# A change to a kernel

A Trainium2 kernel in Tile for eight cores. Each change is traced through the code before it is run; then its result is given, and at the end why.

## The inputs

From the reference program:

~~~python
kernel_name = 'mk_seq_preln_d1_jaxref_r8_008e20'
~~~

The reference program's inputs, by name, type and shape, before any split over the cores:

~~~text
L0_attn_x: bfloat16 [32, 256, 128]
L0_attn_W_in: bfloat16 [512, 128]
L0_attn_conv_w: bfloat16 [256, 1, 4]
L0_attn_conv_b: bfloat16 [256]
L0_attn_W_gate: bfloat16 [96, 256]
L0_attn_W_delta: bfloat16 [256, 64]
L0_attn_delta_bias: bfloat16 [256]
L0_attn_A_log: bfloat16 [256, 16]
L0_attn_D: bfloat16 [256]
L0_attn_W_out: bfloat16 [128, 256]
L0_ffn_gate_w: bfloat16 [8, 128]
L0_ffn_w_gate: bfloat16 [8, 128, 176]
L0_ffn_w_up: bfloat16 [8, 128, 176]
L0_ffn_w_down: bfloat16 [8, 176, 128]
L0_ffn_sw_gate: bfloat16 [128, 352]
L0_ffn_sw_up: bfloat16 [128, 352]
L0_ffn_sw_down: bfloat16 [352, 128]
~~~

## The kernel

This version passes the check below.

~~~python
import numpy as np
import ml_dtypes
import concourse.bass as bass
from concourse import mybir
from concourse.kernels.custom_comms.mesh import tile_mesh_allgather_device
ALU = mybir.AluOpType
AF = mybir.ActivationFunctionType
BF = mybir.dt.bfloat16
F32 = mybir.dt.float32
AX = mybir.AxisListType.X
CORES = ("core_a", "core_b", "hbm")
GROUPS = [list(range(8))]
H2 = 2
NG = 2
S = 16
E = 8
FE = 176
NF = E * FE
NSH = 352
def input_shard_spec():
    return {"L0_attn_x": (CORES, None, None)}
def kernel(tc, ins, outs):
    nc = tc.nc
    out = outs[0][:, :, :]
    V, G, A, PE, SP = nc.vector, nc.gpsimd, nc.scalar, nc.tensor, nc.sync
    I = {k[3:]: v[(slice(None),) * len(v.shape)] for k, v in ins.items()}
    x_d = I["attn_x"]
    cst = np.zeros((128, 192), np.float32)
    cst[:, :128] = np.eye(128)
    cst[:, 128:] = np.tile(np.eye(64), (2, 1))
    cst_d = nc.inline_tensor(cst.astype(ml_dtypes.bfloat16), name="cst")
    with (
        tc.tile_pool(name="w", bufs=1) as wp,
        tc.tile_pool(name="act", bufs=1) as ap,
        tc.tile_pool(name="rot", bufs=2) as rp,
        tc.tile_pool(name="dr", bufs=1, space=bass.MemoryType.DRAM) as dp,
        tc.tile_pool(name="psx", bufs=2, space=bass.MemoryType.PSUM) as px,
        tc.tile_pool(name="psm", bufs=3, space=bass.MemoryType.PSUM) as pm,
        tc.tile_pool(name="psy", bufs=1, space=bass.MemoryType.PSUM) as py,
    ):
        def mm_bank(name, dt=F32, cols=512):
            return pm.tile([128, cols], dt, name=name, tag="mm")
        xt = [wp.tile([128, 4, 128], BF, name=f"x{g}") for g in range(NG)]
        xgd = x_d.rearrange("n (t b) d -> (n t) (b d)", b=4)
        cs = wp.tile([128, 192], BF, name="cs")
        ident = cs[:, :128]
        win = wp.tile([128, 4, 128], BF, name="win")
        cw = wp.tile([128, 2, 4], BF, name="cw")
        wg_ = wp.tile([96, 256], BF, name="wgate")
        wd_ = wp.tile([128, 2, 64], BF, name="wdelta")
        cols = wp.tile([128, 3, 2], BF, name="cols")
        alog = wp.tile([128, 2, S], BF, name="alog")
        wo_ = wp.tile([128, 256], BF, name="wout")
        gw_ = wp.tile([8, 128], BF, name="gw")
        SP.dma_start(out=xt[0][:].rearrange("p b d -> p (b d)"), in_=xgd[:128])
        A.dma_start(out=cs[:], in_=cst_d[:, :])
        SP.dma_start(out=win[:], in_=I["attn_W_in"].rearrange("(a p) d -> p a d", p=128))
        A.dma_start(out=cw[:], in_=I["attn_conv_w"].rearrange("(a p) o k -> p a (o k)", p=128))
        SP.dma_start(out=alog[:], in_=I["attn_A_log"].rearrange("(a p) s -> p a s", p=128))
        SP.dma_start(out=xt[1][:].rearrange("p b d -> p (b d)"), in_=xgd[128:])
        SP.dma_start(out=wg_[:], in_=I["attn_W_gate"])
        SP.dma_start(out=wd_[:], in_=I["attn_W_delta"].rearrange("(a p) r -> p a r", p=128))
        SP.dma_start(out=gw_[:], in_=I["ffn_gate_w"])
        SP.dma_start(out=wo_[:], in_=I["attn_W_out"])
        for i, nm_ in enumerate(("attn_conv_b", "attn_delta_bias", "attn_D")):
            G.dma_start(out=cols[:, i], in_=I[nm_].rearrange("(a p) -> p a", p=128))
        xr = wp.tile([128, 4, 2, 128], BF, name="xr")
        wg = wp.tile([128, 14 * 128], BF, name="wg")
        wu = wp.tile([128, 14 * 128], BF, name="wu")
        wdn = wp.tile([128, 14, 128], BF, name="wdn")
        def load_late():
            SP.dma_start(out=xr[:].rearrange("p n c d -> p n (c d)"), in_=x_d.rearrange("n (t c) d -> t n (c d)", c=2))
            SP.dma_start(out=wu[:, :NF].rearrange("d (e f) -> d e f", e=E),
                         in_=I["ffn_w_up"].rearrange("e d f -> d e f"))
            SP.dma_start(out=wu[:, NF:NF + NSH], in_=I["ffn_sw_up"])
            for j in range(11):
                for e, z in segs[j]:
                    if z is not None:
                        lo = max(128 * j, e * FE)
                        hi = min(128 * j + 128, (e + 1) * FE)
                        SP.dma_start(out=wuz[:, z, lo - 128 * j:hi - 128 * j],
                                     in_=I["ffn_w_up"][e, :, lo - e * FE:hi - e * FE])
            SP.dma_start(out=wg[:, :NF].rearrange("d (e f) -> d e f", e=E),
                         in_=I["ffn_w_gate"].rearrange("e d f -> d e f"))
            SP.dma_start(out=wg[:, NF:NF + NSH], in_=I["ffn_sw_gate"])
            SP.dma_start(out=wdn[:, :11, :], in_=I["ffn_w_down"].rearrange("e f d -> (e f) d")
                         .rearrange("(j p) d -> p j d", p=128))
            SP.dma_start(out=wdn[:, 11:13, :], in_=I["ffn_sw_down"][:256].rearrange("(j p) d -> p j d", p=128))
            SP.dma_start(out=wdn[:96, 13, :], in_=I["ffn_sw_down"][256:])
        xnT = [ap.tile([128, 2, 259], BF, name=f"xnT{g}") for g in range(NG)]
        u = [ap.tile([128, 2, 2, 256], BF, name=f"u{g}") for g in range(NG)]
        so = [ap.tile([128, 2, 2, 256], BF, name=f"so{g}") for g in range(NG)]
        dl = [ap.tile([128, 2, 2, 256], BF, name=f"dl{g}") for g in range(NG)]
        du = [ap.tile([128, 2, 2, 256], BF, name=f"du{g}") for g in range(NG)]
        duT = [ap.tile([128, 4, 2, 128], BF, name=f"duT{g}") for g in range(NG)]
        dgb = [ap.tile([128, 4, S, 64], BF, name=f"dgb{g}") for g in range(NG)]
        cbc = [ap.tile([128, 2, S, 256], BF, name=f"cbc{g}") for g in range(NG)]
        yg = [ap.tile([128, 2, 256], BF, name=f"yg{n}") for n in range(4)]
        NFB = 20
        fb = [ap.tile([128, 2, 2, 256], BF, name=f"fb{i}") for i in range(NFB)]
        bT = [ap.tile([128, 4, S], BF, name=f"bT{g}") for g in range(NG)]
        npow = wp.tile([128, 4], F32, name="npow")
        colf = wp.tile([128, 3, 2], F32, name="colf")
        wint = wp.tile([128, 4, 256], BF, name="wint")
        wot = wp.tile([128, 2, 128], BF, name="wot")
        wbc = wp.tile([128, 2, 32], BF, name="wbc")
        wz = wp.tile([128, 2, 256], BF, name="wz")
        nega = wp.tile([128, 2, S], F32, name="nega")
        ddiag = wp.tile([128, 2, 128], BF, name="ddiag")
        def ln_stats(src, nb):
            st = rp.tile([128, nb, 6], F32, name="st")
            mv = rp.tile([128, nb, 2], F32, name="mv")
            for b in range(nb):
                V.bn_stats(out=st[:, b, :], in_=src[:, b, :])
            for b in range(nb):
                V.bn_aggr(out=mv[:, b, :], in_=st[:, b, :])
            ve = rp.tile([128, nb], F32, name="ve")
            V.tensor_scalar(out=ve[:], in0=mv[:, :, 1], scalar1=1e-5, scalar2=None, op0=ALU.add)
            rs = rp.tile([128, nb], F32, name="rs")
            G.tensor_tensor(out=rs[:], in0=ve[:], in1=npow[:, :nb], op=ALU.pow)
            return mv, rs
        def normalise(dst, src, mv, rs, nb, eng):
            if eng is A:
                nm = rp.tile([128, nb], F32, name="nm")
                V.scalar_tensor_tensor(out=nm[:], in0=mv[:, :, 0], scalar=-1.0, in1=rs[:], op0=ALU.mult, op1=ALU.mult)
            for b in range(nb):
                if eng is A:
                    A.activation(dst[:, b, :], src[:, b, :], AF.Identity, scale=rs[:, b:b + 1], bias=nm[:, b:b + 1])
                else:
                    V.tensor_scalar(out=dst[:, b, :], in0=src[:, b, :], scalar1=mv[:, b, 0:1], scalar2=rs[:, b:b + 1],
                                    op0=ALU.subtract, op1=ALU.mult)
        wout = wp.tile([128, 2, 128], BF, name="woutT")
        gwc = wp.tile([128, 2, 8], BF, name="gwc")
        wog = wp.tile([128, 2, 2, 8], BF, name="wog")
        xrT = wp.tile([128, 4, 2, 128], BF, name="xrT")
        segs = []
        nsplit = 0
        for j in range(11):
            e0 = (128 * j) // FE
            e1 = (128 * j + 127) // FE
            if e0 == e1:
                segs.append([(e0, None)])
            else:
                segs.append([(e0, nsplit), (e1, nsplit + 1)])
                nsplit += 2
        wuz = wp.tile([128, nsplit, 128], BF, name="wuz")
        gh = wp.tile([8, 2, 128], BF, name="gh")
        def prep_router_rows():
            gs = wp.tile([8, 1], F32, name="gs")
            V.tensor_reduce(out=gs[:], in_=gw_[:], axis=AX, op=ALU.add)
            V.tensor_scalar(out=gs[:], in0=gs[:], scalar1=1.0 / 128, scalar2=None, op0=ALU.mult)
            gf = wp.tile([8, 128], F32, name="gf")
            V.tensor_scalar(out=gf[:], in0=gw_[:], scalar1=gs[:], scalar2=None, op0=ALU.subtract)
            V.tensor_copy(out=gh[:, 0, :], in_=gf[:])
            V.tensor_tensor(out=gh[:, 1, :], in0=gf[:], in1=gh[:, 0, :], op=ALU.subtract)
        def prep_router_T():
            pt = bank("pd", "pt1", BF)
            for i in range(2):
                PE.transpose(pt[:, 256 + 8 * i:264 + 8 * i], gh[:, i, :], ident[:8, :8])
            for a in range(2):
                PE.transpose(pt[:, a * 128:(a + 1) * 128], wo_[:, a * 128:(a + 1) * 128], ident)
            return pt
        def prep_router_evac(pt):
            V.tensor_copy(out=gwc[:], in_=pt[:, 256:272].rearrange("p (i e) -> p i e", i=2))
            V.tensor_copy(out=wout[:], in_=pt[:, :256].rearrange("p (a h) -> p a h", a=2))
        def prep_router():
            ptr = prep_router_T()
            yield
            prep_router_evac(ptr)
        def prep_late():
            pw = mm_bank("pw")
            for a in range(2):
                for i in range(2):
                    PE.matmul(pw[:, a * 8:a * 8 + 8], wo_[:, a * 128:(a + 1) * 128], gwc[:, i, :], start=(i == 0), stop=(i == 1))
            yield
            for a in range(2):
                V.tensor_copy(out=wog[:, a, 0, :], in_=pw[:, a * 8:a * 8 + 8])
            for a in range(2):
                V.tensor_tensor(out=wog[:, a, 1, :], in0=pw[:, a * 8:a * 8 + 8], in1=wog[:, a, 0, :], op=ALU.subtract)
            for n in range(4):
                px_ = mm_bank("pxr", BF, 1024)
                for c in range(2):
                    PE.transpose(px_[:, c * 128:(c + 1) * 128], xr[:, n, c, :], ident)
                A.copy(xrT[:, n].rearrange("p c t -> p (c t)"), px_[:, :256])
                yield
        def spread_b(eng, g, s0, s1, bs=range(4)):
            n = s1 - s0
            for b in bs:
                eng.tensor_tensor(out=dgb[g][:, b, s0:s1],
                                  in0=cs[:, 128:].unsqueeze(1).broadcast_to([128, n, 64]),
                                  in1=bT[g][:, b, s0:s1].unsqueeze(2).broadcast_to([128, n, 64]), op=ALU.mult)
        def quarter(t, b):
            return t.rearrange("p q (t b) -> p b (q t)", b=4)[:, b, :]
        zero = wp.tile([128, 512], BF, name="zero")
        def bank(tag, name, dt=F32):
            pool, bufs = {"mm": (pm, 3), "x": (px, 2), "y": (py, 2), "pd": (py, 1)}[tag]
            return pool.tile([128, 512 if dt is F32 else 1024], dt, name=name, tag=tag, bufs=bufs)
        after_start = []
        def input_stage():
            V.memset(zero[:], 0.0)
            V.memset(npow[:], -0.5)
            wps = bank("pd", "warm")
            def warm(n):
                for _ in range(n):
                    PE.matmul(wps[:], zero[:, :128], zero[:], start=True, stop=True)
            warm(9)
            G.memset(xnT[0][:, :, 0:3], 0.0)
            G.memset(xnT[1][:, :, 0:3], 0.0)
            for i in range(8):
                G.memset(fb[i][:, :, :, 0:1], 0.0)
            G.memset(wg[:, NF + NSH:], 0.0)
            G.memset(wu[:, NF + NSH:], 0.0)
            G.memset(wdn[96:, 13, :], 0.0)
            A.activation(nega[:], alog[:], AF.Exp)
            dmy = rp.tile([128, 1], F32, name="dmy")
            A.activation(dmy[:], zero[:, 0:1], AF.Silu)
            cwf = rp.tile([128, 2, 4], F32, name="cwf")
            dg = []
            for a in range(2):
                d_ = rp.tile([128, 2, 256], BF, name="ch", bufs=6)
                dg.append(d_[:].rearrange("p s (x h) -> p (s x) h", x=2))
            def wint_diag(a):
                for k in range(4):
                    V.tensor_scalar(out=dg[a][:, k, :], in0=ident, scalar1=cwf[:, a, k:k + 1], scalar2=None, op0=ALU.mult)
            def wint_mm(a):
                ps = bank("mm", "ps_wint")
                PE.matmul(ps[:], win[:, a, :], dg[a].rearrange("p k h -> p (k h)"), start=True, stop=True)
                return ps[:].rearrange("p (k h) -> p k h", k=4)
            tp = bank("y", "tpx", BF)
            def to_hidden_mm(g, xn):
                for b in range(4):
                    PE.transpose(tp[:, 512 * g + b * 128:512 * g + (b + 1) * 128], xn[:, b, :], ident)
            def to_hidden_evac(g, eng, b0, b1):
                eng(xnT[g][:, :, 3:].rearrange("p q (t b) -> p q b t", b=4)[:, :, b0:b1],
                    tp[:, 512 * g:512 * g + 512].rearrange("p (b q t) -> p q b t", b=4, q=2)[:, :, b0:b1])
            mv0, rs0 = ln_stats(xt[0], 4)
            V.tensor_copy(out=cwf[:], in_=cw[:])
            wint_diag(0)
            G.tensor_copy(out=colf[:], in_=cols[:])
            G.tensor_scalar(out=nega[:], in0=nega[:], scalar1=-1.0, scalar2=0.0, op0=ALU.mult, op1=ALU.add)
            pt2 = bank("y", "pt2", BF)
            for a in range(2):
                PE.transpose(pt2[:, 512 + a * 128:512 + (a + 1) * 128], win[:, 2 + a, :], ident)
            pw0 = wint_mm(0)
            A.copy(wint[:, :, 0:128], pw0)
            for a in range(2):
                PE.transpose(pt2[:64, a * 128:(a + 1) * 128], wd_[:, a, :], ident)
            for a in range(2):
                PE.transpose(pt2[:, 256 + a * 96:256 + a * 96 + 96], wg_[:, a * 128:(a + 1) * 128], ident[:96, :96])
            wdt = wp.tile([64, 256], BF, name="wdt")
            A.copy(wdt[:], pt2[:64, :256])
            xn0 = rp.tile([128, 2, 256], BF, name="hs", bufs=5)[:].rearrange("p s (x h) -> p (s x) h", x=2)
            normalise(xn0, xt[0], mv0, rs0, 4, V)
            to_hidden_mm(0, xn0)
            to_hidden_evac(0, A.copy, 0, 2)
            to_hidden_evac(0, A.copy, 2, 4)
            psd = bank("mm", "psd")
            for a in range(2):
                PE.matmul(psd[:, a * 256:(a + 1) * 256], wg_[:64, a * 128:(a + 1) * 128], wdt[:], start=True, stop=True)
            wint_diag(1)
            pw1 = wint_mm(1)
            A.copy(wint[:, :, 128:256], pw1)
            mv1, rs1 = ln_stats(xt[1], 4)
            G.memset(wuz[:], 0.0)
            for i in range(8, NFB):
                G.memset(fb[i][:, :, :, 0:1], 0.0)
            conv(0, 0, "x")
            conv_act(0, 0)
            V.tensor_copy(out=wot[:], in_=pt2[:, 512:768].rearrange("p (a h) -> p a h", a=2))
            V.tensor_copy(out=wbc[:], in_=pt2[:, 256:448].rearrange("p (a h) -> p a h", a=2)[:, :, 64:96])
            V.tensor_copy(out=wz[:], in_=psd[:].rearrange("p (a h) -> p a h", a=2))
            conv(0, 1, "x")
            conv_act(0, 1)
            xn1 = rp.tile([128, 2, 256], BF, name="hs", bufs=5)[:].rearrange("p s (x h) -> p (s x) h", x=2)
            normalise(xn1, xt[1], mv1, rs1, 4, V)
            delta(0, "x")
            pc = c_mm(0)
            pb = b_mm(0)
            for a in range(2):
                V.tensor_scalar(out=ddiag[:, a, :], in0=ident, scalar1=colf[:, 2, a:a + 1], scalar2=None, op0=ALU.mult)
            prep_router_rows()
            softplus(0)
            delta_u(0, 0)
            transpose_du(0, 0, "pd", evac=False)
            to_hidden_mm(1, xn1)
            b_evac(0, pb)
            spread_b(V, 0, 0, 2)
            transpose_evac(0, 0)
            c_evac(0, pc)
            spread_b(G, 0, 2, 4)
            spread_b(G, 0, 6, 10)
            after_start.append(lambda: to_hidden_evac(1, V.tensor_copy, 0, 4))
            load_late()
        pus = {}
        def conv(g, a, tag, ks=range(4)):
            if (g, a) not in pus:
                pus[g, a] = bank(tag, "pu")
            pu = pus[g, a]
            for k in ks:
                PE.matmul(pu[:], wint[:, k, a * 128:(a + 1) * 128], xnT[g][:, :, k:k + 256],
                          start=(k == 0), stop=(k == 3))
        def conv_act(g, a):
            A.activation(u[g][:, a].rearrange("p q t -> p (q t)"), pus.pop((g, a))[:], AF.Silu, bias=colf[:, 0, a:a + 1])
        pzs = {}
        def delta(g, tag, ms=(0, 1)):
            for m in ms:
                pz = bank(tag, "pz")
                for a in range(2):
                    PE.matmul(pz[:], wz[:, a, m * 128:(m + 1) * 128], u[g][:, a].rearrange("p q t -> p (q t)"),
                              start=(a == 0), stop=(a == 1))
                pzs[g, m] = pz
        def delta_u(g, m):
            V.tensor_tensor(out=du[g][:, m], in0=dl[g][:, m], in1=u[g][:, m], op=ALU.mult)
        def softplus(g, ms=(0, 1)):
            for m in ms:
                A.activation(dl[g][:, m].rearrange("p q t -> p (q t)"), pzs[g, m][:], AF.Softplus, bias=colf[:, 1, m:m + 1])
        def c_mm(g):
            pc = bank("mm", "pc")
            for a in range(2):
                PE.matmul(pc[:S, :], wbc[:, a, 16:32], u[g][:, a].rearrange("p q t -> p (q t)"), start=(a == 0), stop=(a == 1))
            return pc
        def b_mm(g):
            pb = bank("mm", "pb")
            for b in range(4):
                for a in range(2):
                    PE.matmul(pb[:, b * S:(b + 1) * S], quarter(u[g][:, a], b), wbc[:, a, :16],
                              start=(a == 0), stop=(a == 1))
            return pb
        def b_evac(g, pb):
            V.tensor_copy(out=bT[g][:], in_=pb[:, :64].rearrange("p (b s) -> p b s", b=4))
        def c_evac(g, pc):
            csb = rp.tile([S, 2, 256], BF, name="csb")
            (V.tensor_copy if g == 0 else A.copy)(csb[:], pc[:S, :].rearrange("p (q t) -> p q t", q=2))
            cdr = dp.tile([2, S, 256], BF, name=f"cdr{g}")
            SP.dma_start(out=cdr[:, :, :].rearrange("q s t -> s q t"), in_=csb[:])
            for i in range(4):
                for q in range(2):
                    SP.dma_start(out=cbc[g][:, q, 4 * i:4 * i + 4],
                                 in_=cdr[q, 4 * i:4 * i + 4].unsqueeze(0).broadcast_to([128, 4, 256]))
        def outgate(g, tags=("mm", "mm")):
            for a in range(2):
                po = bank(tags[a], "po")
                PE.matmul(po[:], wot[:, a, :], xnT[g][:, :, 3:], start=True, stop=True)
                A.activation(so[g][:, a].rearrange("p q t -> p (q t)"), po[:], AF.Silu)
        tds = {}
        def transpose_du(g, a, tag, evac=True):
            td = bank(tag, "td", BF)
            for b in range(4):
                PE.transpose(td[:, b * 128:(b + 1) * 128], quarter(du[g][:, a], b), ident)
            tds[g, a] = td
            if evac:
                transpose_evac(g, a)
        def transpose_evac(g, a):
            td = tds.pop((g, a))
            V.tensor_copy(out=duT[g][:, :, a, :], in_=td[:, :512].rearrange("p (b h) -> p b h", b=4))
        def first_group():
            spread_b(V, 0, 4, 6)
            yield
            after_start[0]()
            delta_u(0, 1)
            yield
            transpose_du(0, 1, "pd")
            yield
            for s0 in (10, 12, 14):
                spread_b(G, 0, s0, s0 + 2)
                yield
                yield
            yield from prep_router()
        def second_group():
            for a in range(2):
                for i in range(4):
                    conv(1, a, "mm", (i,))
                    yield
            yield
            yield
            conv_act(1, 0)
            conv_act(1, 1)
            outgate(0, ("mm", "pd"))
            yield
            delta(1, "mm", (0,))
            yield
            delta(1, "mm", (1,))
            outgate(1, ("mm", "pd"))
            softplus(1)
            hold[0] = False
            yield
            pb = b_mm(1)
            yield
            b_evac(1, pb)
            yield
            todo = [(V, s0, b0) for s0 in (0, 2) for b0 in (0, 2)] + [(G, s0, b0) for s0 in range(4, 16, 2) for b0 in (0, 2)]
            def piece(i):
                e, s0, b0 = todo[i]
                spread_b(e, 1, s0, s0 + 2, (b0, b0 + 1))
            for i in (4, 5, 6):
                piece(i)
                yield
            pc = c_mm(1)
            piece(7)
            yield
            c_evac(1, pc)
            piece(8)
            yield
            for m in range(2):
                delta_u(1, m)
                piece(9 + 3 * m)
                yield
                transpose_du(1, m, "mm", evac=False)
                piece(2 * m)
                piece(10 + 3 * m)
                yield
                transpose_evac(1, m)
                piece(2 * m + 1)
                piece(11 + 3 * m)
                yield
            piece(15)
        hold = [True]
        fs = {}
        ORDER = [[(a, sp) for blk in range(2) for a in range(2) for sp in range(4 * blk, 4 * blk + 4)],
                 [(a, sp) for a in range(2) for sp in range(8)]]
        def exps(g):
            for i, (a, sp) in enumerate(ORDER[g]):
                f = fb[(16 * g + i) % NFB]
                fs[g, a, sp] = f
                for s in range(2):
                    q = slice(0, 1) if g == 0 and i in SPLIT else slice(0, 2)
                    A.activation(f[:, q, s, 1:], dl[g][:, a, q, 1:], AF.Exp,
                                 scale=nega[:, a, 2 * sp + s:2 * sp + s + 1])
                    yield
                if g == 0 and i == 7:
                    yield from exps_rest(SPLIT[:1])
            done[g] = True
        def exps_rest(units):
            for i, (a, sp) in enumerate(ORDER[0]):
                if i in units:
                    for s in range(2):
                        A.activation(fs[0, a, sp][:, 1, s, 1:], dl[0][:, a, 1, 1:], AF.Exp,
                                     scale=nega[:, a, 2 * sp + s:2 * sp + s + 1])
                        yield
        SPLIT = (0, 11, 12, 13, 14, 15)
        done = [False, False]
        chunks = [(n, a, sp) for n in range(4) for a, sp in ORDER[n // 2]]
        K = len(chunks)
        xbs, chs, yps = {}, {}, {}
        def emit_x(k):
            n, a, sp = chunks[k]
            g, q = divmod(n, 2)
            xb = px.tile([128, 2, 256], F32, name="xb", tag="x")
            for _ in range(0 if k < 12 else 1 if k < 23 else 2 if k < 41 else 0):
                PE.matmul(xb[:].rearrange("p s t -> p (s t)"), ident, zero[:], start=True, stop=True)
            for b in range(4):
                PE.matmul(xb[:].rearrange("p s (t b) -> p s b t", b=4)[:, :, b, :], duT[g][64 * q:64 * q + 64, b, a, :],
                          dgb[g][64 * q:64 * q + 64, b, 2 * sp:2 * sp + 2, :], start=True, stop=True)
            xbs[k] = xb
        def emit_scan(k):
            n, a, sp = chunks[k]
            g, q = divmod(n, 2)
            hs = rp.tile([128, 2, 256], BF, name="hs", bufs=5)
            V.tensor_tensor_scan(out=hs[:].rearrange("p s t -> p (s t)"),
                                 data0=fs[g, a, sp][:, q].rearrange("p s t -> p (s t)"),
                                 data1=xbs.pop(k)[:].rearrange("p s t -> p (s t)"),
                                 initial=0.0, op0=ALU.mult, op1=ALU.add)
            ch = rp.tile([128, 2, 256], BF, name="ch", bufs=6)
            (V if k >= K - 2 or k in (4, 5, 6, 8, 9, 13, 16, 19) or k in (22, 27) else G).tensor_tensor(out=ch[:], in0=hs[:], in1=cbc[g][:, q, 2 * sp:2 * sp + 2], op=ALU.mult)
            chs[k] = ch
        def emit_y(k):
            n, a, sp = chunks[k]
            g, q = divmod(n, 2)
            if sp == 0:
                yps[n, a] = py.tile([128, 256], F32, name="yp", tag="y", bufs=2)
                PE.matmul(yps[n, a][:], ddiag[:, a, :], u[g][:, a, q, :], start=True, stop=False)
            ch = chs.pop(k)
            for s in range(2):
                PE.matmul(yps[n, a][:], ident, ch[:, s, :], start=False, stop=(sp == 7 and s == 1))
        def emit_yg(k):
            n, a, sp = chunks[k]
            if sp == 7:
                g, q = divmod(n, 2)
                V.tensor_tensor(out=yg[n][:, a], in0=yps.pop((n, a))[:], in1=so[g][:, a, q], op=ALU.mult)
        R = {}
        def router(n, mode):
            fast = mode == "fast"
            pace = {"fast": {0: 1, 1: 1, 4: 1, 6: 1}, "late": {1: 1, 4: 1, 6: 1, 13: 1},
                    "slow": {1: 2, 2: 1, 3: 1, 4: 2, 5: 1, 6: 1, 7: 1, 8: 1, 9: 1, 11: 1, 13: 1},
                    "mid": {1: 1, 4: 2, 5: 1, 6: 1, 7: 1, 9: 1, 13: 1}}[mode]
            pp = bank("x" if fast else "mm", "p1")
            p1 = pp[:, :256].rearrange("p (b d) -> p b d", d=128)
            pl = pp[:, 256:272]
            def project(part):
                for i in part:
                    for c in range(2):
                        if i == 0:
                            PE.matmul(p1[:, c, :], ident, xr[:, n, c, :], start=(c == 0), stop=False)
                        else:
                            PE.matmul(p1[:, c, :], ygc(n)[:, i - 1, c, :], wout[:, i - 1, :], start=False, stop=False)
            def logits(part):
                for k in part:
                    for c in range(2):
                        for i in range(2):
                            lhs, rhs = (xrT[:, n, c, :], gwc[:, i, :]) if k == 0 else (ygc(n)[:, k - 1, c, :], wog[:, k - 1, i, :])
                            PE.matmul(pl[:, c * 8:c * 8 + 8], lhs, rhs, start=False, stop=(k == 2 and c == 1 and i == 1))
            project((0, 1))
            logits((0, 1))
            for _ in range(pace.get(0, 0)):
                yield
            project((2,))
            logits((2,))
            lr = pl.rearrange("p (b e) -> p b e", e=8)
            if mode in ("slow", "mid"):
                x1 = rp.tile([128, 2, 128], F32, name="x1", bufs=1)
                ls = rp.tile([128, 2, 8], F32, name="ls")
                A.copy(x1[:], p1)
                A.copy(ls[:], lr)
                p1, lr = x1, ls
            for _ in range(pace.get(1, 0)):
                yield
            st = rp.tile([128, 2, 6], F32, name="st2")
            mv = rp.tile([128, 2, 2], F32, name="mv2")
            for b in range(2):
                V.bn_stats(out=st[:, b, :], in_=p1[:, b, :])
            mx = rp.tile([128, 2, 8], F32, name="mx")
            if not fast:
                for b in range(2):
                    V.max(out=mx[:, b, :], in_=lr[:, b, :])
            for _ in range(pace.get(2, 0)):
                yield
            for b in range(2):
                V.bn_aggr(out=mv[:, b, :], in_=st[:, b, :])
            xn = rp.tile([128, 2, 128], BF, name="xn2")
            mk = rp.tile([128, 2, 8], F32, name="mk")
            if not fast:
                V.tensor_tensor(out=mk[:], in0=lr[:], in1=mx[:, :, 1:2].broadcast_to([128, 2, 8]), op=ALU.is_ge)
            for _ in range(pace.get(3, 0)):
                yield
            ve = rp.tile([128, 2], F32, name="ve2")
            V.tensor_scalar(out=ve[:], in0=mv[:, :, 1], scalar1=1e-5, scalar2=4.0, op0=ALU.add, op1=ALU.mult)
            rh = rp.tile([128, 2], F32, name="rh")
            G.tensor_tensor(out=rh[:], in0=ve[:], in1=npow[:, :2], op=ALU.pow)
            if fast:
                for b in range(2):
                    V.max(out=mx[:, b, :], in_=lr[:, b, :])
                for b in range(2):
                    V.tensor_scalar(out=xn[:, b, :], in0=p1[:, b, :], scalar1=mv[:, b, 0:1], scalar2=None, op0=ALU.subtract)
                V.tensor_tensor(out=mk[:], in0=lr[:], in1=mx[:, :, 1:2].broadcast_to([128, 2, 8]), op=ALU.is_ge)
            for _ in range(pace.get(4, 0)):
                yield
            hb = rp.tile([128, 2], F32, name="hb")
            V.scalar_tensor_tensor(out=hb[:], in0=mx[:, :, 0], scalar=-1.0, in1=rh[:], op0=ALU.mult, op1=ALU.mult)
            th = rp.tile([128, 2, 8], F32, name="th")
            for b in range(2):
                A.activation(th[:, b, :], lr[:, b, :], AF.Tanh, scale=rh[:, b:b + 1], bias=hb[:, b:b + 1])
            if fast:
                dgr = rp.tile([128, 2, 128], BF, name="dgr", bufs=1)
                for b in range(2):
                    V.tensor_scalar(out=dgr[:, b, :], in0=ident, scalar1=rh[:, b:b + 1], scalar2=2.0, op0=ALU.mult, op1=ALU.mult)
            else:
                r2 = rp.tile([128, 2], F32, name="r2")
                V.tensor_scalar(out=r2[:], in0=rh[:], scalar1=2.0, scalar2=None, op0=ALU.mult)
            for _ in range(pace.get(5, 0)):
                yield
            if not fast:
                nm = rp.tile([128, 2], F32, name="nm2")
                V.scalar_tensor_tensor(out=nm[:], in0=mv[:, :, 0], scalar=-1.0, in1=r2[:], op0=ALU.mult, op1=ALU.mult)
                for b in range(2):
                    A.activation(xn[:, b, :], p1[:, b, :], AF.Identity, scale=r2[:, b:b + 1], bias=nm[:, b:b + 1])
            for _ in range(pace.get(6, 0)):
                yield
            xT = rp.tile([128, 256], BF, name="xT")
            om = rp.tile([128, 2, 8], F32, name="om")
            if fast:
                tp = mm_bank("tp2")
                for b in range(2):
                    PE.matmul(tp[:, b * 128:(b + 1) * 128], xn[:, b, :], dgr[:, b, :], start=True, stop=True)
            else:
                tp = mm_bank("tp2", BF, 1024)
                for b in range(2):
                    PE.transpose(tp[:, b * 128:(b + 1) * 128], xn[:, b, :], ident)
                A.copy(xT[:], tp[:, :256])
            if fast:
                A.copy(xT[:], tp[:, :256])
            V.tensor_scalar(out=om[:], in0=th[:], scalar1=-1.0, scalar2=1.0, op0=ALU.mult, op1=ALU.add)
            for _ in range(pace.get(7, 0)):
                yield
            V.reciprocal(out=om[:], in_=om[:])
            for _ in range(pace.get(8, 0)):
                yield
            ee = rp.tile([128, 2, 2, 8], F32, name="ee")
            V.scalar_tensor_tensor(out=ee[:, 1], in0=om[:], scalar=-0.5, in1=mk[:], op0=ALU.add, op1=ALU.mult)
            V.tensor_scalar(out=ee[:, 0], in0=om[:], scalar1=-0.5, scalar2=None, op0=ALU.add)
            for _ in range(pace.get(9, 0)):
                yield
            zz = rp.tile([128, 2, 2], F32, name="zz")
            V.tensor_reduce(out=zz[:], in_=ee[:], axis=AX, op=ALU.add)
            for _ in range(pace.get(10, 0)):
                yield
            den = rp.tile([128, 2], F32, name="den")
            V.scalar_tensor_tensor(out=den[:], in0=zz[:, 0, :], scalar=1e-20, in1=zz[:, 1, :], op0=ALU.mult, op1=ALU.add)
            for _ in range(pace.get(11, 0)):
                yield
            V.reciprocal(out=den[:], in_=den[:])
            for _ in range(pace.get(12, 0)):
                yield
            cm = rp.tile([128, 2, 8], BF, name="cm")
            V.scalar_tensor_tensor(out=cm[:], in0=ee[:, 1], scalar=2.5, in1=den[:].unsqueeze(2).broadcast_to([128, 2, 8]),
                                   op0=ALU.mult, op1=ALU.mult)
            R[n] = (xT[:], cm)
            for _ in range(pace.get(13, 0)):
                yield
            if mode in ("slow", "mid"):
                tcm = mm_bank("tcm", BF, 1024)
                for b in range(2):
                    PE.transpose(tcm[:8, b * 128:(b + 1) * 128], cm[:, b, :], ident)
                cmT = rp.tile([8, 256], BF, name="cmT")
                A.copy(cmT[:], tcm[:8, :256])
                cmd = dp.tile([8, 256], BF, name=f"cmd{n}")
                SP.dma_start(out=cmd[:], in_=cmT[:])
                R["cmd", n] = cmd
                yield
        def warm(k, tag="y"):
            wps = bank(tag, "warm")
            for _ in range(k):
                PE.matmul(wps[:], zero[:, :128], zero[:], start=True, stop=True)
        def ygc(n):
            return yg[n][:].rearrange("p a (t c) -> p a c t", c=2)
        def experts(n, mode):
            xT, cm = R[n]
            sgs, ups = {}, {}
            xc = rp.tile([128, 8, 256], BF, name="xc", bufs=2)
            hT = rp.tile([128, 14, 256], BF, name="hT")
            pds = []
            def start_down():
                pds.append(bank("pd", "pd")[:, :256].rearrange("p (c d) -> p c d", c=2))
                dst = pds[0]
                for c in range(2):
                    PE.matmul(dst[:, c, :], ident, xr[:, n, c, :], start=(c == 0), stop=False)
                for i in range(2):
                    for c in range(2):
                        PE.matmul(dst[:, c, :], ygc(n)[:, i, c, :], wout[:, i, :], start=False, stop=False)
            def gate(jp):
                pg = mm_bank("pg")
                for i in range(2):
                    j = 2 * jp + i
                    PE.matmul(pg[:, i * 256:(i + 1) * 256], wg[:, j * 128:(j + 1) * 128], xT, start=True, stop=True)
                sg = rp.tile([128, 512], BF, name="sg", bufs=7)
                A.activation(sg[:], pg[:], AF.Silu)
                sgs[jp] = sg
            def up(jp, evac=True, tag="mm"):
                pu = bank(tag, "pup")
                for i in range(2):
                    j = 2 * jp + i
                    o = pu[:, i * 256:(i + 1) * 256]
                    if j >= 11:
                        PE.matmul(o, wu[:, j * 128:(j + 1) * 128], xT, start=True, stop=True)
                    else:
                        for z_, (e, z) in enumerate(segs[j]):
                            w = wu[:, j * 128:(j + 1) * 128] if z is None else wuz[:, z, :]
                            PE.matmul(o, w, xc[:, e, :], start=(z_ == 0), stop=(z_ == len(segs[j]) - 1))
                if evac:
                    us = rp.tile([128, 512], BF, name="us", bufs=4)
                    A.copy(us[:], pu[:])
                    pu = us
                ups[jp] = pu
            def glu(jp, eng=V):
                eng.tensor_tensor(out=hT[:, 2 * jp:2 * jp + 2, :].rearrange("p j t -> p (j t)"), in0=sgs.pop(jp)[:],
                                  in1=ups.pop(jp)[:], op=ALU.mult)
            def down(*jps):
                for jp in jps:
                    for c in range(2):
                        for j in (2 * jp, 2 * jp + 1):
                            PE.matmul(pds[0][:, c, :], hT[:, j, c * 128:(c + 1) * 128], wdn[:, j, :], start=False,
                                      stop=(j == 11 and c == 1))
            def weights(e, tag="mm"):
                pcb = bank(tag, "pcb")
                for i in range(2):
                    for c in range(2):
                        PE.matmul(pcb[:, (2 * i + c) * 128:(2 * i + c + 1) * 128],
                                  cm[:, c, e + i:e + i + 1].broadcast_to([128, 128]), ident, start=True, stop=True)
                return pcb[:].rearrange("p (e t) -> p e t", e=2)
            def weigh(eng, e0, e1, w):
                eng.tensor_tensor(out=xc[:, e0:e1], in0=xT.unsqueeze(1).broadcast_to([128, e1 - e0, 256]), in1=w, op=ALU.mult)
            if mode == "tail":
                cw = rp.tile([128, 8, 256], BF, name="cmb", bufs=1)
                start_down()
                gate(6)
                gate(0)
                up(6, False, "x")
                gate(1)
                gate(2)
                w0 = weights(0, "y")
                w2 = weights(2, "y")
                glu(6)
                weigh(V, 0, 2, w0)
                A.copy(cw[:, 4:6], weights(4, "x"))
                weigh(V, 2, 4, w2)
                gate(3)
                up(0, False, "x")
                glu(0)
                weigh(G, 4, 5, cw[:, 4:5])
                weigh(G, 5, 6, cw[:, 5:6])
                A.copy(cw[:, 6:8], weights(6, "y"))
                up(1, False, "y")
                glu(1)
                weigh(V, 6, 8, cw[:, 6:8])
                gate(4)
                up(2, False, "x")
                glu(2)
                gate(5)
                down(6)
                up(3, False, "y")
                glu(3)
                up(4, False, "x")
                glu(4)
                up(5, True, "y")
                glu(5)
                down(0, 1)
                down(2, 3, 4, 5)
            else:
                cmb = rp.tile([128, 8, 256], BF, name="cmb", bufs=1)
                def spread_w(e):
                    A.copy(cmb[:, e:e + 2], weights(e))
                def wv(e0, e1):
                    weigh(V, e0, e1, cmb[:, e0:e1])
                def wg1(e):
                    weigh(G, e, e + 1, cmb[:, e:e + 1])
                if mode == "mid":
                    for e0, e1 in ((0, 3), (3, 8)):
                        SP.dma_start(out=cmb[:, e0:e1], in_=R["cmd", n][e0:e1, :].unsqueeze(0).broadcast_to([128, e1 - e0, 256]))
                    steps = [
                        (gate, 6, gate, 0),
                        (up, 6, gate, 1),
                        (gate, 2),
                        (glu, 6, wv, (0, 3), wg1, 3, wg1, 4, gate, 3),
                        (up, 0, wg1, 5, gate, 4),
                        (up, 1, wg1, 6, gate, 5),
                        (up, 2, glu, 0, wg1, 7),
                        (up, 3, glu, 1),
                        (up, 4, glu, 2),
                        (up, 5, glu, 3),
                        (start_down, (), glu, 4),
                        (down, (6, 0), glu, 5),
                        (down, (1, 2, 3)),
                        (down, (4, 5)),
                    ]
                else:
                    steps = [
                        (spread_w, 0, spread_w, 2, gate, 6),
                        (spread_w, 4, spread_w, 6, wv, (0, 2), gate, 0),
                        (up, 6, wv, (2, 4), wg1, 4, wg1, 5, gate, 1),
                        (up, 0, gate, 2, gate, 3, wg1, 6, wg1, 7),
                        (up, 1, up, 2, glu, 6, glu, 0),
                        (up, 3, gate, 4, gate, 5),
                        (up, 4, glu, 1, glu, 2),
                        (up, 5, glu, 3),
                        (glu, 4, glu, 5, start_down, (), down, (6, 0)),
                        (down, (1, 2, 3, 4, 5)),
                    ]
                for i, st_ in enumerate(steps):
                    if i == len(steps) - 3 and mode == "mid":
                        every = rp.tile([128, 8, 256], BF, name="every", bufs=1)
                        block = tc.collective(replica_groups=GROUPS, shared_outs=[every[:]], sems=1)
                        cc = block.__enter__()
                    for fn, arg in zip(st_[::2], st_[1::2]):
                        fn(*(arg if isinstance(arg, tuple) else (arg,)))
                    if i + 1 < len(steps):
                        yield
            res = rp.tile([128, 2, 128], BF, name="res")
            A.copy(res[:], pds[0])
            flat = res[:].rearrange("p c d -> p (c d)")
            if mode == "mid":
                (recv,) = cc.sems
                inc = cc.remote_dma_broadcast_einops(every[:], flat, remote_sem=recv, repeat="R p f -> S p R f")
                cc.wait_inc(recv, inc, acquire=[every[:]])
                block.__exit__(None, None, None)
            else:
                every = rp.tile([128, 8, 256], BF, name="every", bufs=1)
                tile_mesh_allgather_device(tc, every[:], flat, "R p f -> S p R f", replica_groups=GROUPS)
            SP.dma_start(out=out.rearrange("(r n) (t c) d -> n t r (c d)", n=4, c=2)[n], in_=every[:])
        def middle(n):
            yield from router(n, ("slow", "mid")[n])
            while not done[1]:
                yield
            yield from experts(n, "mid")
        def third():
            yield from router(2, "late")
            yield from experts(2, "late")
        def run(gen):
            for _ in gen:
                pass
        ET = mybir.EngineType
        with tc.manual_schedule(engines={ET.DVE, ET.Activation, ET.PE, ET.Pool}):
            input_stage()
            ex0 = exps(0)
            def later():
                yield from exps_rest(SPLIT[1:])
                yield from exps(1)
            ex1 = later()
            def step(gen, n):
                for _ in range(n):
                    next(gen, None)
            step(ex0, 6)
            emit_x(0)
            BURST = 3
            side = []
            starts = {0: [first_group()], BURST: [second_group()], 20: [prep_late()], 25: [middle(0)], 36: [middle(1)], 51: [third()]}
            yn = gn = ylast = 0
            for k in range(K):
                if k + 1 < K:
                    emit_x(k + 1)
                for _ in range(2):
                    if next(ex0, True) is True and not hold[0]:
                        next(ex1, None)
                emit_scan(k)
                if k < 4:
                    warm(4 if k < 3 else 2, "mm")
                if k < K - 1:
                    while yn <= k - (4 if 12 <= k < 46 else 2 if k == K - 2 else 3):
                        emit_y(yn)
                        yn += 1
                for j in range(gn, ylast):
                    emit_yg(j)
                gn = max(gn, ylast)
                ylast = yn
                if k == K - 1:
                    emit_y(yn)
                    yn += 1
                    last = router(3, "fast")
                    next(last)
                    for j in range(yn, K):
                        emit_y(j)
                side += starts.get(k, [])
                for gen in list(side):
                    try:
                        next(gen)
                    except StopIteration:
                        side.remove(gen)
            for j in range(gn, K):
                emit_yg(j)
            next(last)
            next(last)
            for gen in side:
                run(gen)
            run(last)
            run(experts(3, "tail"))
~~~

## The check

Each version is built for the chip and then run in the instruction-level simulator with its race detector on. The run must end, and the outputs must be finite and agree with the reference within bounds. A version can fail by a data race, a semaphore race, a deadlock, NaN or inf, wrong values, a read of memory that it has not written, or a refusal by the build. The simulator fills memory that was never written with NaN and refuses most reads of bytes that still belong to an earlier tile. Tile gives a tile its slot at its first write; tiles of one tag take their slots in the order in which the code first writes them, while other ready work may be reordered; a deadlock over slots is found when the kernel is built.

## Change 1, to the kernel above

~~~diff
--- before.py
+++ after.py
@@ -34,8 +34,8 @@
         tc.tile_pool(name="act", bufs=1) as ap,
         tc.tile_pool(name="rot", bufs=2) as rp,
         tc.tile_pool(name="dr", bufs=1, space=bass.MemoryType.DRAM) as dp,
-        tc.tile_pool(name="psx", bufs=2, space=bass.MemoryType.PSUM) as px,
-        tc.tile_pool(name="psm", bufs=3, space=bass.MemoryType.PSUM) as pm,
+        tc.tile_pool(name="psx", bufs=3, space=bass.MemoryType.PSUM) as px,
+        tc.tile_pool(name="psm", bufs=2, space=bass.MemoryType.PSUM) as pm,
         tc.tile_pool(name="psy", bufs=1, space=bass.MemoryType.PSUM) as py,
     ):
         def mm_bank(name, dt=F32, cols=512):
@@ -193,7 +193,7 @@
             return t.rearrange("p q (t b) -> p b (q t)", b=4)[:, b, :]
         zero = wp.tile([128, 512], BF, name="zero")
         def bank(tag, name, dt=F32):
-            pool, bufs = {"mm": (pm, 3), "x": (px, 2), "y": (py, 2), "pd": (py, 1)}[tag]
+            pool, bufs = {"mm": (pm, 2), "x": (px, 3), "y": (py, 2), "pd": (py, 1)}[tag]
             return pool.tile([128, 512 if dt is F32 else 1024], dt, name=name, tag=tag, bufs=bufs)
         after_start = []
         def input_stage():
@@ -380,7 +380,7 @@
             delta(1, "mm", (0,))
             yield
             delta(1, "mm", (1,))
-            outgate(1, ("mm", "pd"))
+            outgate(1, ("pd", "pd"))
             softplus(1)
             hold[0] = False
             yield
@@ -636,8 +636,8 @@
                 for i in range(2):
                     for c in range(2):
                         PE.matmul(dst[:, c, :], ygc(n)[:, i, c, :], wout[:, i, :], start=False, stop=False)
-            def gate(jp):
-                pg = mm_bank("pg")
+            def gate(jp, tag="mm"):
+                pg = bank(tag, "pg")
                 for i in range(2):
                     j = 2 * jp + i
                     PE.matmul(pg[:, i * 256:(i + 1) * 256], wg[:, j * 128:(j + 1) * 128], xT, start=True, stop=True)
@@ -684,7 +684,7 @@
                 gate(6)
                 gate(0)
                 up(6, False, "x")
-                gate(1)
+                gate(1, "x")
                 gate(2)
                 w0 = weights(0, "y")
                 w2 = weights(2, "y")
@@ -799,17 +799,20 @@
                     next(gen, None)
             step(ex0, 6)
             emit_x(0)
+            emit_x(1)
             BURST = 3
             side = []
             starts = {0: [first_group()], BURST: [second_group()], 20: [prep_late()], 25: [middle(0)], 36: [middle(1)], 51: [third()]}
             yn = gn = ylast = 0
             for k in range(K):
-                if k + 1 < K:
-                    emit_x(k + 1)
+                if k and k + 2 < K:
+                    emit_x(k + 2)
                 for _ in range(2):
                     if next(ex0, True) is True and not hold[0]:
                         next(ex1, None)
                 emit_scan(k)
+                if k == 0:
+                    emit_x(2)
                 if k < 4:
                     warm(4 if k < 3 else 2, "mm")
                 if k < K - 1:
~~~

### Trace

1. The hunks in order.
   - Pools: `psx` goes from 2 to 3 buffers and `psm` from 3 to 2.
   - `bank`: the same numbers for tags "mm" and "x".
   - `second_group`: `outgate(1, ...)` takes "pd" twice instead of "mm" then "pd".
   - `gate` gains a `tag` argument and calls `bank(tag, "pg")`.
   - Tail experts: `gate(1)` becomes `gate(1, "x")`.
   - Main loop: `emit_x(1)` moves ahead of the loop. `emit_x(k + 2)` runs at the top for k ≥ 1, and `emit_x(2)` runs after `emit_scan(0)`. This touches the "x" slots and the reads of `duT` and `dgb`.

2. PSUM space. The tags now take x 3, mm 2, y 2 and pd 1, which is 8 banks, the number the Trainium skill's PSUM page gives per partition. `mm_bank` and `emit_x` pass no `bufs`, so they take the pool values 2 and 3, equal to those in `bank`. The space fits exactly.

3. Do two "mm" slots suffice in `input_stage`? The order is ps_wint(0), psd, ps_wint(1), pc, pb.
   - ps_wint(0) is emptied by `A.copy(wint[:, :, 0:128], pw0)` before ps_wint(1) is written.
   - psd lives until the `wz` copy on VectorE, and ps_wint(1) until its `A.copy`. Both copies are written before `c_mm(0)`.
   - pc and pb are then the only two live, and `b_evac` and `c_evac` empty them with no other "mm" write between.

   No cycle arises here.

4. Do two "mm" slots suffice in `second_group`?
   - It starts at k = 3. The bank of `conv(1, 0)` opens at k = 3 and that of `conv(1, 1)` at k = 7, and both stay open until `conv_act` at k = 13.
   - The last `warm(..., "mm")` comes at k = 3 ahead of the side generators. Its matmuls need no evacuation.
   - `prep_router` uses "pd", and `prep_late` begins at k = 20, so nothing asks for a third "mm" bank in the interval.
   - At k = 14 and 15 the two `pz` banks fill both slots until `softplus(1)`. In that gap the old `outgate(1, ("mm", "pd"))` would have asked for a third; the new one asks for "pd" twice. The first "pd" bank is emptied by its own Silu activation before the second is written, and that activation waits only for its matmul.

   This closes.

5. Later "mm" traffic.
   - At k = 21, `pc` opens beside `pw`. `prep_late` then copies `pw` out on VectorE before its first `px_` bank, so a slot comes free.
   - At k = 22, `c_evac` runs first.
   - The held `td` bank leaves one slot for `px_` and for the slow router's `pp`, each emptied by an ACT copy written directly after.
   - The "late" router holds `pp` for several trips. The `gate` and `up` banks of `middle(1)` then go through the other slot one at a time, each followed by its own ACT evacuation.

   No slot wait depends on a later instruction of its own queue.

6. The tail. `up(6, False, "x")`, `gate(1, "x")` and `weights(4, "x")` are the first three "x" banks. `gate(1, "x")` and `weights(4, "x")` are emptied by ACT. `up(6)` is emptied by `glu(6)`, written before the next "x" request, `up(0, False, "x")`. The router's own "x" bank has had its last reader by then. `bank(tag, "pg")` with "mm" gives the same shape as `mm_bank("pg")`.

7. The "x" slots at the loop start.
   - The sequence is pu(0,0), pu(0,1), pz 0, pz 1, xb 0, xb 1, xb 2. With three slots pz 1 reuses pu(0,0)'s after `conv_act(0, 0)`, xb 0 follows pu(0,1), xb 1 follows pz 0 and xb 2 follows pz 1. All those readers are issued on ACT earlier.
   - In the middle, trip k = 10 writes xb 12 into the slot of xb 9, whose scan was issued at k = 9.
   - The last is `emit_x(63)` at k = 61, after scan 60.

   Slots are sound.

8. Data for the earlier `emit_x` calls, since each moved read must follow its write. `emit_x(k)` reads `duT[g][..., b, a, :]` and `dgb[g][..., b, 2 * sp:2 * sp + 2, :]`. `ORDER[0]` begins (0,0), (0,1), (0,2), (0,3), (1,0). `input_stage` writes `dgb[0]` for s 0–1, 2–3 and 6–9, by `spread_b(V, 0, 0, 2)`, `spread_b(G, 0, 2, 4)` and `spread_b(G, 0, 6, 10)`. It writes `duT[0]` for a = 0 only, by `transpose_evac(0, 0)`.
   - `emit_x(0)` needs s 0–1 and `emit_x(1)` needs s 2–3; both are written.
   - `emit_x(2)` is chunk (0, 0, 2) and needs s 4–5. Who writes them? Only `spread_b(V, 0, 4, 6)`, the first line of `first_group`.

9. When does that line run? `starts[0]` is appended by `side += starts.get(k, [])` and advanced by `next(gen)`, both at the end of trip k = 0. The new `if k == 0: emit_x(2)` stands directly after `emit_scan(k)`, above them. So in traced order the four matmuls of xb 2 read `dgb[0][0:64, b, 4:6, :]` before any instruction has written it. Before the change `emit_x(2)` ran at the top of k = 1, after that step.

10. Could the dependency tracking put the write first? Tile derives order from the traced accesses: a read traced first makes the later write wait on it (write after read). PE is also under `manual_schedule`. `dgb0` is one tile in a pool with one buffer and its own name, and no other line writes those bytes. The read therefore sees the never-written fill, NaN, on every schedule.

11. Does the same shift strike again? `emit_x(3)` at k = 1 needs s 6–7, which is written. `emit_x(4)` at the top of k = 2 is chunk (0, 1, 0) and reads `duT[0][..., 1, :]`. That half is written by `transpose_du(0, 1, "pd")`, the third step of `first_group`, at the end of k = 2. This is a second read before its write. The later spreads 10–15 come at k = 3, 5 and 7, while chunk 8 (a = 0, sp = 4, s 8–9) already has its data and chunk 9 (s 10–11) is emitted at k = 7, so those hold.

12. Weighing. Slots and banks show no cycle, so the build should finish. The certain fault met first is xb 2's matmuls reading `dgb[0]` columns 4–5 that nothing has written; the read of `duT[0]` with a = 1 follows. The forecast is a failure by a read of memory never written.

Verdict before the run: it reads memory that it has not written, or goes out of bounds (chance of passing: 3 in 100).

### Result

The version read memory that it had not written, or went out of bounds.

~~~text
concourse.bass_interp.WorkerFailure: Worker process crashed during simulation: 1 (exit code 1), 2 (exit code 1), 3 (exit code 1), 4 (exit code 1), 5 (exit code 1), 6 (exit code 1), 7 (exit code 1), 8 (exit code 1)
Worker 1 raised RuntimeError: Attempt to read data for sbuf tensor dgb0_154 (id: 33) accessed memory that's uninitialized
(The other workers' errors are in this exception's `raised`, and on stderr.)
~~~

## Trying a fix

Trace steps 8 and 9 found this: the message's `dgb0_154` is `dgb[0]`, whose columns 4–5 xb 2 reads ahead of `spread_b(V, 0, 4, 6)`. Step 11 names the second slip, xb 4 against `duT[0]` with a = 1. Both emissions must follow their trip's generators.

~~~diff
--- before.py
+++ after.py
@@ -806,5 +806,5 @@
             yn = gn = ylast = 0
             for k in range(K):
-                if k and k + 2 < K:
+                if k not in (0, 2) and k + 2 < K:
                     emit_x(k + 2)
                 for _ in range(2):
@@ -812,6 +812,4 @@
                         next(ex1, None)
                 emit_scan(k)
-                if k == 0:
-                    emit_x(2)
                 if k < 4:
                     warm(4 if k < 3 else 2, "mm")
@@ -837,4 +835,6 @@
                     except StopIteration:
                         side.remove(gen)
+                if k in (0, 2):
+                    emit_x(k + 2)
             for j in range(gn, K):
                 emit_yg(j)
~~~

xb 2 now follows the spread of s 4–5 and xb 4 follows `transpose_du(0, 1, "pd")` with its evacuation. Chunks stay in order, each still two ahead of the next trip's top, and xb 4 takes the slot of xb 1 after scan 1. Later chunks have their data: chunk 32 at k = 30 follows the last `piece(15)` at k = 29. The remaining risk is a slot cycle among the two "mm" banks; the order of evacuations shows none. Chance of passing: 88 in 100.

The patched version passed the check.

The pass confirms that both reads now follow their writes and that the three-and-two bank split builds. The patch cures the fault but keeps chunk 4 behind scan 2, giving up that part of the lead; "each still two ahead of the next trip's top" is false: xb 2 is one ahead of scan 1, and xb 4 is one ahead of scan 3. Chunk 2 could instead be served by a spread in `input_stage`; that was not tried. The version was not run on a chip.

## Why change 1 failed

Tile orders by traced accesses, so a read traced first makes the later write wait for it; this comes from Tile's dependency tracking and the code's order. Before the change, `emit_x(k + 1)` put each chunk after the previous trip's generators. A chip would be harmed too: the matmuls would multiply whatever SBUF held, giving a wrong `xb` for the scan (not run).

The trace in hindsight. Steps 8 and 9 decided the verdict and hold. Step 5 misplaces two overlaps: at k = 25 `transpose_evac(1, 0)` is written before the slow router's `pp`, so `td` is not held beside it, and `gate(5)`, the last gate of `middle(1)`, comes at k = 50, so only `up(3)` and `up(4)` of `middle(1)` share the tag with the late router's `pp` (k = 51 to 53). Neither changes its conclusion.

Step 11's second fault is real in the code, but the failing run stopped before showing it.

The slot reasoning of steps 2 to 7 fits the outcome: the failing version's build finished, and the patched version passes with the same bank split.

To carry over. When a software-pipelined loop issues a producer one trip earlier, list for each early call the exact slices it reads and find the trip and position at which a side generator writes them; look hardest at the trips near a fill: here the first few, and those before chunk 32, where the second group's data begins to be read.
